# A change to a kernel

A Trainium2 kernel in raw Bass. Each change is traced through the code before it is run; then its result is given, and at the end why.

## The reference

~~~python
import numpy as np
import jax
import jax.numpy as jnp
def _softmax(x, axis=-1):
    return jax.nn.softmax(x, axis=axis)
def _gelu(x):
    return jax.nn.gelu(x, approximate=True)
def _silu(x):
    return jax.nn.silu(x)
def _sigmoid(x):
    return jax.nn.sigmoid(x)
def _layernorm(x, axis=-1, eps=1e-05):
    m = jnp.mean(x, axis=axis, keepdims=True)
    v = jnp.var(x, axis=axis, keepdims=True)
    return (x - m) / jnp.sqrt(v + eps)
def _scatter_add(tgt, idx, src, axis=0):
    return tgt.at[idx].add(src)
def _segment_sum(src, seg, n):
    return jax.ops.segment_sum(src, seg, n)
kernel_name = 'mk_cond_resid_d1_seqx_r4_9cdeb0'
def setup_inputs(seed: int=0):
    np.random.seed(seed)
    _w = jnp.asarray
    def _rec_inputs():
        import jax
        import jax.numpy as jnp
        _rk = jax.random.key(seed)
        x = -0.0003929 + 0.9999 * jax.random.normal(jax.random.fold_in(_rk, 1), (64, 64, 256), jnp.float32)
        _lenS = 64 - jax.random.randint(jax.random.fold_in(_rk, 7), (64,), 0, max(1, 64 // 4) + 1, jnp.int32)
        _lenS2 = 64 - jax.random.randint(jax.random.fold_in(_rk, 8), (64,), 0, max(1, 64 // 4) + 1, jnp.int32)
        itok_B_0_63 = jax.random.randint(jax.random.fold_in(_rk, 11), (64,), 0, 64, jnp.int32)
        return (x, itok_B_0_63)
    x, itok_B_0_63 = _rec_inputs()
    def _L0_cond_setup():
        import jax, jax.numpy as jnp
        import numpy as np
        NUM_CATEGORIES = 64
        INPUT_DIM = 256
        HIDDEN_DIM = 256
        B = 64
        S = 64
        key = jax.random.key(seed)
        kx, kc, kw = jax.random.split(key, 3)
        x = jax.random.normal(kx, (B, S, INPUT_DIM), dtype=jnp.float32)
        cat_ids = jax.random.randint(kc, (B,), 0, NUM_CATEGORIES, dtype=jnp.int32)
        W = 0.02 * jax.random.normal(kw, (NUM_CATEGORIES, INPUT_DIM, HIDDEN_DIM), dtype=jnp.float32)
        b = jnp.zeros((NUM_CATEGORIES, HIDDEN_DIM), dtype=jnp.float32)
        return {'x': x, 'cat_ids': cat_ids, 'W': W, 'b': b}
    _L0_cond_all = _L0_cond_setup()
    _L0_cond_in = {k: v for k, v in _L0_cond_all.items() if k in ('W', 'b')}
    del _L0_cond_all
    return {'x': x, 'itok_B_0_63': itok_B_0_63, 'L0_cond_W': _L0_cond_in['W'], 'L0_cond_b': _L0_cond_in['b']}
def reference(x, itok_B_0_63, L0_cond_W, L0_cond_b):
    import jax
    import jax.numpy as jnp
    def _L0_cond_ref(x, cat_ids, W, b):
        import jax, jax.numpy as jnp
        import numpy as np
        NUM_CATEGORIES = 64
        INPUT_DIM = 256
        HIDDEN_DIM = 256
        B = 64
        S = 64
        selected_W = W[cat_ids]
        selected_b = b[cat_ids]
        out = jnp.einsum('bsd,bdh->bsh', x, selected_W) + selected_b[:, None, :]
        return out
    x = x + _L0_cond_ref(x, itok_B_0_63, L0_cond_W, L0_cond_b)
    return x
_drawn_inputs = setup_inputs
def setup_inputs(seed=0):
    import zlib
    import numpy as np
    out = dict(_drawn_inputs(seed))
    spreads = {'L0_cond_b': (0.0, 0.1)}
    factors = {}
    for name, (base, spread) in spreads.items():
        noise = np.random.default_rng([zlib.crc32(name.encode()), seed]).standard_normal(out[name].shape)
        drawn = base * np.exp(spread * noise) if base else spread * noise
        out[name] = jnp.asarray(drawn.astype(out[name].dtype))
    for name, factor in factors.items():
        out[name] = (out[name] * factor).astype(out[name].dtype)
    return out
~~~

## The kernel

This version passes the check below.

~~~python
import concourse.bass as bass
from concourse import mybir
from contextlib import ExitStack
def conditional_residual(nc, x, cat_ids, w, bias, out):
    f32, bf16, i32 = mybir.dt.float32, mybir.dt.bfloat16, mybir.dt.int32
    ALU = mybir.AluOpType
    ACT = mybir.ActivationFunctionType
    P = 128
    B, S, D = x.shape
    C, _, H = w.shape
    E = D // P
    PAIR = P // S
    TILES = 2
    G = PAIR * TILES
    GROUPS = B // G
    RING = 4
    PASSES = GROUPS // RING
    PARTS = 3
    BAND = 32
    BANDS = B // BAND
    SLOTS = 2
    x_dram = x.rearrange("(g t b) s d -> g (b s) t d", t=TILES, b=PAIR)
    out_dram = out.rearrange("(g t b) s d -> g (b s) t d", t=TILES, b=PAIR)
    w_dram = w.rearrange("c (p e) h -> c p (e h)", e=E)
    ids_dram = cat_ids.rearrange("(o b) -> o b", o=1)
    with ExitStack() as ctx:
        def sb(name, shape, dt):
            return ctx.enter_context(nc.sbuf_tensor(name, shape, dt))
        def ps(name, shape, dt):
            return ctx.enter_context(nc.psum_tensor(name, shape, dt))
        def sem(name):
            return ctx.enter_context(nc.semaphore(name))
        w_sb = sb("w_sb", [P, C * E * H], f32)
        x_sb = sb("x_sb", [P, RING, TILES, D], f32)
        xt_sb = sb("xt_sb", [P, RING, TILES, E, P], f32)
        out_sb = sb("out_sb", [P, RING, TILES, H], f32)
        base_sb = sb("base_sb", [P, RING, TILES, H], f32)
        ids_all = sb("ids_all", [P, B], i32)
        ids_col = sb("ids_col", [B, 1], i32)
        first_row = sb("first_row", [1, B], i32)
        earlier = sb("earlier", [B, B], f32)
        repeats = sb("repeats", [B, B], bf16)
        ones_col = sb("ones_col", [B, 1], bf16)
        category = sb("category", [C, 1], f32)
        ident = sb("ident", [P, P], f32)
        table = sb("table", [C, H], f32)
        has_category = sb("has_category", [C, BANDS, PARTS, BAND], f32)
        rest = sb("rest", [PARTS * BAND, BANDS, H], f32)
        low = sb("low", [PARTS * BAND, BANDS, H], f32)
        mid = sb("mid", [PARTS * BAND, BANDS, H], bf16)
        bias_parts = sb("bias_parts", [PARTS * BAND, BANDS, H], bf16)
        own_rows = sb("own_rows", [PARTS * BAND, BAND, S], bf16)
        xt_ps = [ps(f"xt_ps{n}", [P, TILES, E, P], f32) for n in range(SLOTS)]
        bias_ps = [ps(f"bias_ps{n}", [P, TILES, H], f32) for n in range(SLOTS)]
        out_ps = [[ps(f"out_ps{n}_{b}", [S, TILES, H], f32) for b in range(PAIR)] for n in range(SLOTS)]
        ids_loaded = sem("ids_loaded")
        ids_col_loaded = sem("ids_col_loaded")
        table_loaded = sem("table_loaded")
        earlier_step = sem("earlier_step")
        ident_step = sem("ident_step")
        own_step = sem("own_step")
        category_made = sem("category_made")
        repeats_made = sem("repeats_made")
        counted = sem("counted")
        first_made = sem("first_made")
        has_category_made = sem("has_category_made")
        bias_gathered = sem("bias_gathered")
        split_step = sem("split_step")
        bias_split = sem("bias_split")
        x_loaded = [sem(f"x_loaded{k}") for k in range(RING)]
        w_loaded = [sem(f"w_loaded{n}") for n in range(RING * G)]
        transposed = sem("transposed")
        xt_ready = sem("xt_ready")
        bias_spread = sem("bias_spread")
        based = sem("based")
        multiplied = sem("multiplied")
        added = sem("added")
        stored = [sem(f"stored{k}") for k in range(RING)]
        block = ctx.enter_context(nc.Block())
        def passes(eng, body):
            body(0, first=True, last=False)
            with eng.Fori(1, PASSES - 1) as i:
                body(i, first=False, last=False)
            body(PASSES - 1, first=False, last=True)
        def values(eng, row, start, n, top):
            return nc.values_load_multi_w_load_instructions(
                row[0:1, bass.ds(start, n)], engines=[eng.engine], min_val=0, max_val=top,
                skip_runtime_bounds_check_because="category numbers are below C by the reference's contract")[1]
        @block.sync
        def _(sp):
            sp.dma_start(ids_all[:, :], ids_dram.to_broadcast([P, B])).then_inc(ids_loaded, 16)
            sp.dma_start(ids_col[:, :], cat_ids.rearrange("(b o) -> b o", o=1)).then_inc(ids_col_loaded, 16)
            def load_w(n, cat, cond):
                sp.dma_start(w_sb[:, bass.ds(cat * (E * H), E * H)], w_dram[bass.ds(cat, 1)].rearrange("c p f -> (c p) f"),
                             **cond).then_inc(w_loaded[n], 16)
            def load_ws(k, start, reuse):
                cats = values(sp, ids_all, start, G, C - 1)
                firsts = values(sp, first_row, start, G, 1)
                for n in range(G):
                    slot = k * G + n
                    if reuse is not None:
                        sp.wait_ge(w_loaded[slot], 16 * reuse)
                    load_w(slot, cats[n], {"cond": firsts[n]})
            sp.wait_ge(ids_loaded, 16)
            cat0 = values(sp, ids_all, 0, 1, C - 1)[0]
            load_w(0, cat0, {})
            for k in range(1, RING):
                sp.dma_start(x_sb[:, k], x_dram[k]).then_inc(x_loaded[k], 16)
            sp.wait_ge(first_made, 1)
            cats = values(sp, ids_all, 1, G - 1, C - 1)
            firsts = values(sp, first_row, 1, G - 1, 1)
            for n in range(1, G):
                load_w(n, cats[n - 1], {"cond": firsts[n - 1]})
            for k in range(1, RING):
                load_ws(k, k * G, None)
            def body(i, first, last):
                if last:
                    return
                for k in range(RING):
                    load_ws(k, (i + 1) * (RING * G) + k * G, i + 1)
                    sp.wait_ge(added, PAIR * (i * RING + k + 1))
                    sp.dma_start(x_sb[:, k], x_dram[bass.ds((i + 1) * RING + k, 1)].rearrange("g p t d -> (g p) t d")).then_inc(x_loaded[k], 16)
            passes(sp, body)
        @block.scalar
        def _(act):
            act.dma_start(x_sb[:, 0], x_dram[0]).then_inc(x_loaded[0], 16)
            act.dma_start(table[:, :], bias).then_inc(table_loaded, 16)
            def copy_xt(i, k, first):
                act.wait_ge(transposed, i * RING + k + 1)
                if not first:
                    act.wait_ge(multiplied, (i - 1) * RING + k + 1)
                nc.scalar.activation(xt_sb[:, k], xt_ps[k % SLOTS][:], ACT.Copy).then_inc(xt_ready, 1)
            copy_xt(0, 0, True)
            def body(i, first, last):
                for k in range(RING):
                    if k < RING - 1:
                        copy_xt(i, k + 1, first)
                    elif not last:
                        copy_xt(i + 1, 0, False)
                    act.wait_ge(added, PAIR * (i * RING + k + 1))
                    act.dma_start(out_dram[bass.ds(i * RING + k, 1)].rearrange("g p t d -> (g p) t d"), out_sb[:, k]).then_inc(stored[k], 16)
            passes(act, body)
            for k in range(RING):
                act.wait_ge(stored[k], 16 * PASSES)
        @block.gpsimd
        def _(pool):
            nc.gpsimd.memset(earlier[:], 1.0).then_inc(earlier_step, 1)
            nc.gpsimd.memset(ident[:], 0.0).then_inc(ident_step, 1)
            nc.gpsimd.iota(category[:], pattern=[[0, 1]], base=0, channel_multiplier=1,
                           allow_small_or_imprecise_dtypes=True).then_inc(category_made, 1)
            nc.gpsimd.memset(own_rows[:], 0.0).then_inc(own_step, 1)
            pool.wait_ge(earlier_step, 1)
            nc.gpsimd.affine_select(out=earlier[:], in_=earlier[:], compare_op=ALU.is_gt, fill=0.0, base=0,
                                    pattern=[[1, B]], channel_multiplier=-1).then_inc(earlier_step, 1)
            pool.wait_ge(ident_step, 1)
            nc.gpsimd.affine_select(out=ident[:], in_=ident[:], compare_op=ALU.not_equal, fill=1.0, base=0,
                                    pattern=[[-1, P]], channel_multiplier=1).then_inc(ident_step, 1)
            pool.wait_ge(ident_step, 2)
            for part in range(PARTS):
                pool.wait_ge(own_step, part + 1)
                rows = own_rows[part * BAND:(part + 1) * BAND]
                nc.gpsimd.affine_select(out=rows, in_=rows, compare_op=ALU.not_equal, fill=1.0, base=0,
                                        pattern=[[-1, BAND], [0, S]], channel_multiplier=1).then_inc(own_step, 1)
        @block.vector
        def _(dve):
            nc.vector.memset(ones_col[:], 1.0)
            dve.wait_ge(earlier_step, 2)
            dve.wait_ge(ids_loaded, 16)
            dve.wait_ge(ids_col_loaded, 16)
            nc.vector.scalar_tensor_tensor(out=repeats[:], in0=ids_all[0:B, :], scalar=ids_col[:, 0:1], in1=earlier[:],
                                           op0=ALU.is_equal, op1=ALU.mult).then_inc(repeats_made, 1)
            dve.wait_ge(category_made, 1)
            for part in range(PARTS):
                last = nc.vector.tensor_scalar(has_category[:, :, part, :], ids_all[0:C, :].rearrange("c (n b) -> c n b", b=BAND),
                                               category[:, 0:1], None, ALU.is_equal)
            last.then_inc(has_category_made, 1)
            dve.wait_ge(counted, 1)
            nc.vector.tensor_scalar(first_row[:], out_ps[1][0][0:1, 0, 0:B], 0.0, None, ALU.is_equal).then_inc(first_made, 1)
            dve.wait_ge(bias_gathered, 1)
            nc.vector.tensor_copy(bias_parts[:], bias_ps[1][0:PARTS * BAND]).then_inc(split_step, 1)
            dve.wait_ge(split_step, 1)
            nc.vector.tensor_tensor(rest[:], bias_ps[1][0:PARTS * BAND], bias_parts[:], ALU.subtract).then_inc(split_step, 1)
            dve.wait_ge(split_step, 2)
            nc.vector.tensor_copy(mid[:], rest[:]).then_inc(split_step, 1)
            dve.wait_ge(split_step, 3)
            nc.vector.tensor_tensor(low[:], rest[:], mid[:], ALU.subtract).then_inc(split_step, 1)
            nc.vector.tensor_copy(bias_parts[BAND:2 * BAND], mid[BAND:2 * BAND])
            dve.wait_ge(split_step, 4)
            nc.vector.tensor_copy(bias_parts[2 * BAND:3 * BAND], low[2 * BAND:3 * BAND]).then_inc(bias_split, 1)
            def add_base(i, k, first):
                dve.wait_ge(bias_spread, i * RING + k + 1)
                nc.vector.tensor_tensor(base_sb[:, k], bias_ps[k % SLOTS][:], x_sb[:, k], ALU.add).then_inc(based, 1)
            add_base(0, 0, True)
            def body(i, first, last):
                for k in range(RING):
                    if k < RING - 1:
                        add_base(i, k + 1, first)
                    elif not last:
                        add_base(i + 1, 0, False)
                    dve.wait_ge(multiplied, i * RING + k + 1)
                    dve.wait_ge(based, i * RING + k + 1)
                    if not first:
                        dve.wait_ge(stored[k], 16 * i)
                    for b in range(PAIR):
                        rows = slice(b * S, (b + 1) * S)
                        nc.vector.tensor_tensor(out_sb[rows, k], out_ps[k % SLOTS][b][:], base_sb[rows, k], ALU.add).then_inc(added, 1)
            passes(dve, body)
        @block.tensor
        def _(pe):
            def prepare(i, k, first):
                g = i * RING + k
                early = first and k < SLOTS
                pe.wait_ge(x_loaded[k], 16 * (i + 1))
                if not early:
                    pe.wait_ge(xt_ready, g - SLOTS + 1)
                for t in range(TILES):
                    for e in range(E):
                        last = nc.tensor.transpose(xt_ps[k % SLOTS][:, t, e, :], x_sb[:, k, t, e::E], ident[:])
                last.then_inc(transposed, 1)
                if not early:
                    pe.wait_ge(based, g - SLOTS + 1)
                for t in range(TILES):
                    tile = g * TILES + t
                    band, at = tile // (BAND // PAIR), tile % (BAND // PAIR)
                    last = nc.tensor.matmul(bias_ps[k % SLOTS][:, t, :], own_rows[:, bass.ds(at * PAIR, PAIR), :],
                                            bias_parts[:, band, :], start=True, stop=True)
                last.then_inc(bias_spread, 1)
            def products(i, k, first):
                g = i * RING + k
                cats = values(pe, ids_all, g * G, G, C - 1)
                if not (first and k < SLOTS):
                    pe.wait_ge(added, PAIR * (g - SLOTS + 1))
                pe.wait_ge(xt_ready, g + 1)
                for t in range(TILES):
                    for b in range(PAIR):
                        n = t * PAIR + b
                        pe.wait_ge(w_loaded[k * G + n], 16 * (i + 1))
                        for e in range(E):
                            last = nc.tensor.matmul(out_ps[k % SLOTS][b][:, t, :], xt_sb[:, k, t, e, b * S:(b + 1) * S],
                                                    w_sb[:, bass.ds(cats[n] * (E * H) + e * H, H)],
                                                    start=(e == 0), stop=(e == E - 1))
                last.then_inc(multiplied, 1)
            pe.wait_ge(repeats_made, 1)
            nc.tensor.matmul(out_ps[1][0][0:1, 0, 0:B], ones_col[:], repeats[:], start=True, stop=True).then_inc(counted, 1)
            pe.wait_ge(has_category_made, 1)
            pe.wait_ge(table_loaded, 16)
            for n in range(BANDS):
                last = nc.tensor.matmul(bias_ps[1][0:PARTS * BAND, n, :], has_category[:, n].rearrange("c p b -> c (p b)"), table[:],
                                        start=True, stop=True)
            last.then_inc(bias_gathered, 1)
            pe.wait_ge(ident_step, 2)
            pe.wait_ge(own_step, 1 + PARTS)
            pe.wait_ge(bias_split, 1)
            pe.wait_ge(ids_loaded, 16)
            prepare(0, 0, True)
            def body(i, first, last):
                for k in range(RING):
                    if k < RING - 1:
                        prepare(i, k + 1, first)
                    elif not last:
                        prepare(i + 1, 0, False)
                    products(i, k, first)
            passes(pe, body)
_INS = ["x", "itok_B_0_63", "L0_cond_W", "L0_cond_b"]
def kernel(**inputs):
    import numpy as np
    import concourse.bacc as bacc
    from concourse import mybir as mb
    from concourse.bass_utils import run_bass_kernel_spmd
    nc = bacc.Bacc("TRN2", target_bir_lowering=False, num_devices=1)
    arrays, args = {}, []
    for name in _INS:
        a = np.ascontiguousarray(inputs[name])
        arrays[f"in_{name}"] = a
        args.append(nc.dram_tensor(f"in_{name}", a.shape, mb.dt.from_np(a.dtype), kind="ExternalInput").ap())
    shape, dtype = inputs["x"].shape, np.dtype("float32")
    out = nc.dram_tensor("out", shape, mb.dt.from_np(dtype), kind="ExternalOutput").ap()
    conditional_residual(nc, *args, out)
    return run_bass_kernel_spmd(nc, [arrays], core_ids=[0]).results[0]["out"]
~~~

## The check

Each version is built for the chip and then run in the instruction-level simulator with its race detector on. The run must end, and the outputs must be finite and agree with the reference within bounds. A version can fail by a data race, a semaphore race, a deadlock, NaN or inf, wrong values, a read of memory that it has not written, or a refusal by the build. The simulator fills memory that was never written with NaN and refuses most reads of bytes that still belong to an earlier tile. The race detector takes semaphore waits and drains, with what follows from them, as order. Queue order serves between TensorE's matmuls and transposes, except in the row-tile case below; on another engine it does not order a compute instruction's write after an earlier compute instruction's read, whatever the distance. It also counts as data races, when nothing orders them, two engines on one PSUM bank and 32-partition quadrant, reads included; two matmuls from different row tiles of one tiling mode into one bank and quadrant; and two Pool instructions in which different Q7 cores both read or both write the same 16 partitions, the cores being counted from each operand's start partition. A wait on an engine's compute instruction covers its earlier compute instructions. Most reads of SBUF or PSUM bytes last written under another tensor's name are refused, padding included.

## Change 1, to the kernel above

~~~diff
--- before.py
+++ after.py
@@ -15,14 +15,13 @@
     GROUPS = B // G
     RING = 4
     PASSES = GROUPS // RING
+    SLOTS = 2
     PARTS = 3
     BAND = 32
     BANDS = B // BAND
-    SLOTS = 2
     x_dram = x.rearrange("(g t b) s d -> g (b s) t d", t=TILES, b=PAIR)
     out_dram = out.rearrange("(g t b) s d -> g (b s) t d", t=TILES, b=PAIR)
     w_dram = w.rearrange("c (p e) h -> c p (e h)", e=E)
-    ids_dram = cat_ids.rearrange("(o b) -> o b", o=1)
     with ExitStack() as ctx:
         def sb(name, shape, dt):
             return ctx.enter_context(nc.sbuf_tensor(name, shape, dt))
@@ -31,17 +30,19 @@
         def sem(name):
             return ctx.enter_context(nc.semaphore(name))
         w_sb = sb("w_sb", [P, C * E * H], f32)
+        w_ring = sb("w_ring", [P, SLOTS, G, E, H], f32)
         x_sb = sb("x_sb", [P, RING, TILES, D], f32)
         xt_sb = sb("xt_sb", [P, RING, TILES, E, P], f32)
         out_sb = sb("out_sb", [P, RING, TILES, H], f32)
-        base_sb = sb("base_sb", [P, RING, TILES, H], f32)
-        ids_all = sb("ids_all", [P, B], i32)
+        ids_all = sb("ids_all", [C, B], i32)
         ids_col = sb("ids_col", [B, 1], i32)
         first_row = sb("first_row", [1, B], i32)
+        after = sb("after", [B, B], f32)
         earlier = sb("earlier", [B, B], f32)
         repeats = sb("repeats", [B, B], bf16)
         ones_col = sb("ones_col", [B, 1], bf16)
         category = sb("category", [C, 1], f32)
+        off_diagonal = sb("off_diagonal", [P, P], f32)
         ident = sb("ident", [P, P], f32)
         table = sb("table", [C, H], f32)
         has_category = sb("has_category", [C, BANDS, PARTS, BAND], f32)
@@ -49,17 +50,22 @@
         low = sb("low", [PARTS * BAND, BANDS, H], f32)
         mid = sb("mid", [PARTS * BAND, BANDS, H], bf16)
         bias_parts = sb("bias_parts", [PARTS * BAND, BANDS, H], bf16)
+        off_band = sb("off_band", [PARTS * BAND, BAND], f32)
         own_rows = sb("own_rows", [PARTS * BAND, BAND, S], bf16)
         xt_ps = [ps(f"xt_ps{n}", [P, TILES, E, P], f32) for n in range(SLOTS)]
-        bias_ps = [ps(f"bias_ps{n}", [P, TILES, H], f32) for n in range(SLOTS)]
-        out_ps = [[ps(f"out_ps{n}_{b}", [S, TILES, H], f32) for b in range(PAIR)] for n in range(SLOTS)]
+        out_ps = [ps(f"out_ps{n}", [P, TILES, H], f32) for n in range(RING)]
+        count_ps = ps("count_ps", [1, 512], f32)
+        gather_ps = ps("gather_ps", [PARTS * BAND, BANDS, H], f32)
         ids_loaded = sem("ids_loaded")
         ids_col_loaded = sem("ids_col_loaded")
         table_loaded = sem("table_loaded")
-        earlier_step = sem("earlier_step")
-        ident_step = sem("ident_step")
-        own_step = sem("own_step")
+        after_made = sem("after_made")
+        off_diagonal_made = sem("off_diagonal_made")
+        off_band_made = sem("off_band_made")
         category_made = sem("category_made")
+        earlier_made = sem("earlier_made")
+        ident_made = sem("ident_made")
+        own_rows_made = sem("own_rows_made")
         repeats_made = sem("repeats_made")
         counted = sem("counted")
         first_made = sem("first_made")
@@ -69,102 +75,110 @@
         bias_split = sem("bias_split")
         x_loaded = [sem(f"x_loaded{k}") for k in range(RING)]
         w_loaded = [sem(f"w_loaded{n}") for n in range(RING * G)]
+        w_copied = [sem("w_copied_by_act"), sem("w_copied_by_dve")]
         transposed = sem("transposed")
         xt_ready = sem("xt_ready")
-        bias_spread = sem("bias_spread")
-        based = sem("based")
         multiplied = sem("multiplied")
         added = sem("added")
         stored = [sem(f"stored{k}") for k in range(RING)]
         block = ctx.enter_context(nc.Block())
-        def passes(eng, body):
-            body(0, first=True, last=False)
+        def passes(eng, ahead, finish):
+            def one(i, first, last):
+                for k in range(RING):
+                    if k < RING - 1:
+                        ahead(i, k + 1, first)
+                    elif not last:
+                        ahead(i + 1, 0, False)
+                    finish(i, k, first)
+            ahead(0, 0, True)
+            one(0, True, False)
             with eng.Fori(1, PASSES - 1) as i:
-                body(i, first=False, last=False)
-            body(PASSES - 1, first=False, last=True)
+                one(i, False, False)
+            one(PASSES - 1, False, True)
         def values(eng, row, start, n, top):
             return nc.values_load_multi_w_load_instructions(
                 row[0:1, bass.ds(start, n)], engines=[eng.engine], min_val=0, max_val=top,
                 skip_runtime_bounds_check_because="category numbers are below C by the reference's contract")[1]
+        def slot(cat):
+            return w_sb[:, bass.ds(cat * (E * H), E * H)]
+        def copy_weights(eng, copy, mine, i, k, first):
+            cats = values(eng, ids_all, (i * RING + k) * G, G, C - 1)
+            if not (first and k < SLOTS):
+                eng.wait_ge(multiplied, i * RING + k - SLOTS + 1)
+            for n in range(G):
+                eng.wait_ge(w_loaded[k * G + n], 16 * (i + 1))
+                if n % 2 == mine:
+                    copy(w_ring[:, k % SLOTS, n].rearrange("p e h -> p (e h)"), slot(cats[n])).then_inc(w_copied[mine], 1)
         @block.sync
         def _(sp):
-            sp.dma_start(ids_all[:, :], ids_dram.to_broadcast([P, B])).then_inc(ids_loaded, 16)
+            sp.dma_start(ids_all[:, :], cat_ids.rearrange("(o b) -> o b", o=1).to_broadcast([C, B])).then_inc(ids_loaded, 16)
             sp.dma_start(ids_col[:, :], cat_ids.rearrange("(b o) -> b o", o=1)).then_inc(ids_col_loaded, 16)
-            def load_w(n, cat, cond):
-                sp.dma_start(w_sb[:, bass.ds(cat * (E * H), E * H)], w_dram[bass.ds(cat, 1)].rearrange("c p f -> (c p) f"),
-                             **cond).then_inc(w_loaded[n], 16)
-            def load_ws(k, start, reuse):
-                cats = values(sp, ids_all, start, G, C - 1)
-                firsts = values(sp, first_row, start, G, 1)
-                for n in range(G):
-                    slot = k * G + n
-                    if reuse is not None:
-                        sp.wait_ge(w_loaded[slot], 16 * reuse)
-                    load_w(slot, cats[n], {"cond": firsts[n]})
-            sp.wait_ge(ids_loaded, 16)
-            cat0 = values(sp, ids_all, 0, 1, C - 1)[0]
-            load_w(0, cat0, {})
             for k in range(1, RING):
                 sp.dma_start(x_sb[:, k], x_dram[k]).then_inc(x_loaded[k], 16)
+            def load_weights(k, n, cat, **cond):
+                sp.dma_start(slot(cat), w_dram[bass.ds(cat, 1)].rearrange("c p f -> (c p) f"), **cond).then_inc(w_loaded[k * G + n], 16)
+            sp.wait_ge(ids_loaded, 16)
+            load_weights(0, 0, values(sp, ids_all, 0, 1, C - 1)[0])
             sp.wait_ge(first_made, 1)
-            cats = values(sp, ids_all, 1, G - 1, C - 1)
-            firsts = values(sp, first_row, 1, G - 1, 1)
-            for n in range(1, G):
-                load_w(n, cats[n - 1], {"cond": firsts[n - 1]})
-            for k in range(1, RING):
-                load_ws(k, k * G, None)
-            def body(i, first, last):
-                if last:
-                    return
+            for k in range(RING):
+                cats = values(sp, ids_all, k * G, G, C - 1)
+                firsts = values(sp, first_row, k * G, G, 1)
+                for n in range(G):
+                    if (k, n) != (0, 0):
+                        load_weights(k, n, cats[n], cond=firsts[n])
+            def load_next_pass(i, k):
+                cats = values(sp, ids_all, ((i + 1) * RING + k) * G, G, C - 1)
+                firsts = values(sp, first_row, ((i + 1) * RING + k) * G, G, 1)
+                for n in range(G):
+                    sp.wait_ge(w_loaded[k * G + n], 16 * (i + 1))
+                    load_weights(k, n, cats[n], cond=firsts[n])
+                sp.wait_ge(added, i * RING + k + 1)
+                sp.dma_start(x_sb[:, k], x_dram[bass.ds((i + 1) * RING + k, 1)].rearrange("g p t d -> (g p) t d")).then_inc(x_loaded[k], 16)
+            with sp.Fori(0, PASSES - 1) as i:
                 for k in range(RING):
-                    load_ws(k, (i + 1) * (RING * G) + k * G, i + 1)
-                    sp.wait_ge(added, PAIR * (i * RING + k + 1))
-                    sp.dma_start(x_sb[:, k], x_dram[bass.ds((i + 1) * RING + k, 1)].rearrange("g p t d -> (g p) t d")).then_inc(x_loaded[k], 16)
-            passes(sp, body)
+                    load_next_pass(i, k)
         @block.scalar
         def _(act):
             act.dma_start(x_sb[:, 0], x_dram[0]).then_inc(x_loaded[0], 16)
             act.dma_start(table[:, :], bias).then_inc(table_loaded, 16)
-            def copy_xt(i, k, first):
+            def copy(dst, src):
+                return nc.scalar.activation(dst, src, ACT.Copy)
+            def ahead(i, k, first):
                 act.wait_ge(transposed, i * RING + k + 1)
                 if not first:
                     act.wait_ge(multiplied, (i - 1) * RING + k + 1)
-                nc.scalar.activation(xt_sb[:, k], xt_ps[k % SLOTS][:], ACT.Copy).then_inc(xt_ready, 1)
-            copy_xt(0, 0, True)
-            def body(i, first, last):
-                for k in range(RING):
-                    if k < RING - 1:
-                        copy_xt(i, k + 1, first)
-                    elif not last:
-                        copy_xt(i + 1, 0, False)
-                    act.wait_ge(added, PAIR * (i * RING + k + 1))
-                    act.dma_start(out_dram[bass.ds(i * RING + k, 1)].rearrange("g p t d -> (g p) t d"), out_sb[:, k]).then_inc(stored[k], 16)
-            passes(act, body)
+                copy(xt_sb[:, k], xt_ps[k % SLOTS][:]).then_inc(xt_ready, 1)
+                if first and k == 0:
+                    act.wait_ge(ids_loaded, 16)
+                copy_weights(act, copy, 0, i, k, first)
+            def finish(i, k, first):
+                act.wait_ge(added, i * RING + k + 1)
+                act.dma_start(out_dram[bass.ds(i * RING + k, 1)].rearrange("g p t d -> (g p) t d"), out_sb[:, k]).then_inc(stored[k], 16)
+            passes(act, ahead, finish)
             for k in range(RING):
                 act.wait_ge(stored[k], 16 * PASSES)
         @block.gpsimd
         def _(pool):
-            nc.gpsimd.memset(earlier[:], 1.0).then_inc(earlier_step, 1)
-            nc.gpsimd.memset(ident[:], 0.0).then_inc(ident_step, 1)
-            nc.gpsimd.iota(category[:], pattern=[[0, 1]], base=0, channel_multiplier=1,
-                           allow_small_or_imprecise_dtypes=True).then_inc(category_made, 1)
-            nc.gpsimd.memset(own_rows[:], 0.0).then_inc(own_step, 1)
-            pool.wait_ge(earlier_step, 1)
-            nc.gpsimd.affine_select(out=earlier[:], in_=earlier[:], compare_op=ALU.is_gt, fill=0.0, base=0,
-                                    pattern=[[1, B]], channel_multiplier=-1).then_inc(earlier_step, 1)
-            pool.wait_ge(ident_step, 1)
-            nc.gpsimd.affine_select(out=ident[:], in_=ident[:], compare_op=ALU.not_equal, fill=1.0, base=0,
-                                    pattern=[[-1, P]], channel_multiplier=1).then_inc(ident_step, 1)
-            pool.wait_ge(ident_step, 2)
+            def count(out, columns, step, multiplier):
+                return nc.gpsimd.iota(out, pattern=[[step, columns]], base=0, channel_multiplier=multiplier,
+                                      allow_small_or_imprecise_dtypes=True)
+            count(off_diagonal[:], P, -1, 1).then_inc(off_diagonal_made, 1)
+            count(after[:], B, 1, -1).then_inc(after_made, 1)
+            count(category[:], 1, 0, 1).then_inc(category_made, 1)
             for part in range(PARTS):
-                pool.wait_ge(own_step, part + 1)
-                rows = own_rows[part * BAND:(part + 1) * BAND]
-                nc.gpsimd.affine_select(out=rows, in_=rows, compare_op=ALU.not_equal, fill=1.0, base=0,
-                                        pattern=[[-1, BAND], [0, S]], channel_multiplier=1).then_inc(own_step, 1)
+                if part == 0:
+                    pool.wait_ge(category_made, 1)
+                else:
+                    pool.wait_ge(off_band_made, part)
+                count(off_band[part * BAND:(part + 1) * BAND, :], BAND, -1, 1).then_inc(off_band_made, 1)
         @block.vector
         def _(dve):
             nc.vector.memset(ones_col[:], 1.0)
-            dve.wait_ge(earlier_step, 2)
+            dve.wait_ge(off_diagonal_made, 1)
+            nc.vector.tensor_scalar(ident[:], off_diagonal[:], 0.0, None, ALU.is_equal).then_inc(ident_made, 1)
+            dve.wait_ge(after_made, 1)
+            nc.vector.tensor_scalar(earlier[:], after[:], 0.0, None, ALU.is_gt).then_inc(earlier_made, 1)
+            dve.wait_ge(earlier_made, 1)
             dve.wait_ge(ids_loaded, 16)
             dve.wait_ge(ids_col_loaded, 16)
             nc.vector.scalar_tensor_tensor(out=repeats[:], in0=ids_all[0:B, :], scalar=ids_col[:, 0:1], in1=earlier[:],
@@ -175,11 +189,14 @@
                                                category[:, 0:1], None, ALU.is_equal)
             last.then_inc(has_category_made, 1)
             dve.wait_ge(counted, 1)
-            nc.vector.tensor_scalar(first_row[:], out_ps[1][0][0:1, 0, 0:B], 0.0, None, ALU.is_equal).then_inc(first_made, 1)
+            nc.vector.tensor_scalar(first_row[:], count_ps[0:1, 0:B], 0.0, None, ALU.is_equal).then_inc(first_made, 1)
+            dve.wait_ge(off_band_made, PARTS)
+            nc.vector.tensor_scalar(own_rows[:], off_band[:].unsqueeze(2).to_broadcast([PARTS * BAND, BAND, S]),
+                                    0.0, None, ALU.is_equal).then_inc(own_rows_made, 1)
             dve.wait_ge(bias_gathered, 1)
-            nc.vector.tensor_copy(bias_parts[:], bias_ps[1][0:PARTS * BAND]).then_inc(split_step, 1)
+            nc.vector.tensor_copy(bias_parts[:], gather_ps[:]).then_inc(split_step, 1)
             dve.wait_ge(split_step, 1)
-            nc.vector.tensor_tensor(rest[:], bias_ps[1][0:PARTS * BAND], bias_parts[:], ALU.subtract).then_inc(split_step, 1)
+            nc.vector.tensor_tensor(rest[:], gather_ps[:], bias_parts[:], ALU.subtract).then_inc(split_step, 1)
             dve.wait_ge(split_step, 2)
             nc.vector.tensor_copy(mid[:], rest[:]).then_inc(split_step, 1)
             dve.wait_ge(split_step, 3)
@@ -187,80 +204,57 @@
             nc.vector.tensor_copy(bias_parts[BAND:2 * BAND], mid[BAND:2 * BAND])
             dve.wait_ge(split_step, 4)
             nc.vector.tensor_copy(bias_parts[2 * BAND:3 * BAND], low[2 * BAND:3 * BAND]).then_inc(bias_split, 1)
-            def add_base(i, k, first):
-                dve.wait_ge(bias_spread, i * RING + k + 1)
-                nc.vector.tensor_tensor(base_sb[:, k], bias_ps[k % SLOTS][:], x_sb[:, k], ALU.add).then_inc(based, 1)
-            add_base(0, 0, True)
-            def body(i, first, last):
-                for k in range(RING):
-                    if k < RING - 1:
-                        add_base(i, k + 1, first)
-                    elif not last:
-                        add_base(i + 1, 0, False)
-                    dve.wait_ge(multiplied, i * RING + k + 1)
-                    dve.wait_ge(based, i * RING + k + 1)
-                    if not first:
-                        dve.wait_ge(stored[k], 16 * i)
-                    for b in range(PAIR):
-                        rows = slice(b * S, (b + 1) * S)
-                        nc.vector.tensor_tensor(out_sb[rows, k], out_ps[k % SLOTS][b][:], base_sb[rows, k], ALU.add).then_inc(added, 1)
-            passes(dve, body)
+            def ahead(i, k, first):
+                copy_weights(dve, nc.vector.tensor_copy, 1, i, k, first)
+            def finish(i, k, first):
+                dve.wait_ge(multiplied, i * RING + k + 1)
+                if not first:
+                    dve.wait_ge(stored[k], 16 * i)
+                nc.vector.tensor_tensor(out_sb[:, k], out_ps[k][:], x_sb[:, k], ALU.add).then_inc(added, 1)
+            passes(dve, ahead, finish)
         @block.tensor
         def _(pe):
-            def prepare(i, k, first):
+            def ahead(i, k, first):
                 g = i * RING + k
-                early = first and k < SLOTS
                 pe.wait_ge(x_loaded[k], 16 * (i + 1))
-                if not early:
+                if not (first and k < SLOTS):
                     pe.wait_ge(xt_ready, g - SLOTS + 1)
                 for t in range(TILES):
                     for e in range(E):
                         last = nc.tensor.transpose(xt_ps[k % SLOTS][:, t, e, :], x_sb[:, k, t, e::E], ident[:])
                 last.then_inc(transposed, 1)
-                if not early:
-                    pe.wait_ge(based, g - SLOTS + 1)
+                if first and k == 0:
+                    pe.wait_ge(own_rows_made, 1)
+                    pe.wait_ge(bias_split, 1)
+                if not first:
+                    pe.wait_ge(added, (i - 1) * RING + k + 1)
                 for t in range(TILES):
                     tile = g * TILES + t
                     band, at = tile // (BAND // PAIR), tile % (BAND // PAIR)
-                    last = nc.tensor.matmul(bias_ps[k % SLOTS][:, t, :], own_rows[:, bass.ds(at * PAIR, PAIR), :],
-                                            bias_parts[:, band, :], start=True, stop=True)
-                last.then_inc(bias_spread, 1)
-            def products(i, k, first):
+                    nc.tensor.matmul(out_ps[k][:, t, :], own_rows[:, bass.ds(at * PAIR, PAIR), :], bias_parts[:, band, :],
+                                     start=(t == 0), stop=False, skip_group_check=True)
+            def finish(i, k, first):
                 g = i * RING + k
-                cats = values(pe, ids_all, g * G, G, C - 1)
-                if not (first and k < SLOTS):
-                    pe.wait_ge(added, PAIR * (g - SLOTS + 1))
                 pe.wait_ge(xt_ready, g + 1)
                 for t in range(TILES):
-                    for b in range(PAIR):
-                        n = t * PAIR + b
-                        pe.wait_ge(w_loaded[k * G + n], 16 * (i + 1))
-                        for e in range(E):
-                            last = nc.tensor.matmul(out_ps[k % SLOTS][b][:, t, :], xt_sb[:, k, t, e, b * S:(b + 1) * S],
-                                                    w_sb[:, bass.ds(cats[n] * (E * H) + e * H, H)],
-                                                    start=(e == 0), stop=(e == E - 1))
+                    for half in range(2):
+                        pe.wait_ge(w_copied[half], g * TILES + t + 1)
+                    for e in range(E):
+                        for b in range(PAIR):
+                            last = nc.tensor.matmul(out_ps[k][b * S:(b + 1) * S, t, :], xt_sb[:, k, t, e, b * S:(b + 1) * S],
+                                                    w_ring[:, k % SLOTS, t * PAIR + b, e, :],
+                                                    start=False, stop=(e == E - 1), skip_group_check=True)
                 last.then_inc(multiplied, 1)
             pe.wait_ge(repeats_made, 1)
-            nc.tensor.matmul(out_ps[1][0][0:1, 0, 0:B], ones_col[:], repeats[:], start=True, stop=True).then_inc(counted, 1)
+            nc.tensor.matmul(count_ps[0:1, 0:B], ones_col[:], repeats[:], start=True, stop=True).then_inc(counted, 1)
             pe.wait_ge(has_category_made, 1)
             pe.wait_ge(table_loaded, 16)
             for n in range(BANDS):
-                last = nc.tensor.matmul(bias_ps[1][0:PARTS * BAND, n, :], has_category[:, n].rearrange("c p b -> c (p b)"), table[:],
-                                        start=True, stop=True)
+                last = nc.tensor.matmul(gather_ps[:, n, :], has_category[:, n].rearrange("c p b -> c (p b)"), table[:],
+                                        start=(n == 0), stop=True, skip_group_check=True)
             last.then_inc(bias_gathered, 1)
-            pe.wait_ge(ident_step, 2)
-            pe.wait_ge(own_step, 1 + PARTS)
-            pe.wait_ge(bias_split, 1)
-            pe.wait_ge(ids_loaded, 16)
-            prepare(0, 0, True)
-            def body(i, first, last):
-                for k in range(RING):
-                    if k < RING - 1:
-                        prepare(i, k + 1, first)
-                    elif not last:
-                        prepare(i + 1, 0, False)
-                    products(i, k, first)
-            passes(pe, body)
+            pe.wait_ge(ident_made, 1)
+            passes(pe, ahead, finish)
 _INS = ["x", "itok_B_0_63", "L0_cond_W", "L0_cond_b"]
 def kernel(**inputs):
     import numpy as np
~~~

### Trace

1. The diff in order.
 - Constants: `SLOTS` moves; `ids_dram` goes.
 - SBUF: adds `w_ring`, `after`, `off_diagonal`, `off_band`; drops `base_sb`; `ids_all` becomes `[C, B]`.
 - PSUM: `bias_ps` and the paired `out_ps` become four `out_ps` of `[P, TILES, H]`, plus `count_ps` and `gather_ps`.
 - Semaphores: step semaphores become `*_made`; `w_copied` is new; `bias_spread` and `based` go.
 - `passes` takes `ahead`/`finish`; `copy_weights` is new on ScalarE and VectorE.
 - sync: one `Fori(0, PASSES - 1)`, with `added` counted once per group.
 - scalar and vector: weight copies; one add per group.
 - gpsimd: iotas only. VectorE makes `ident`, `earlier`, `own_rows`.
 - tensor: bias, then products, accumulate in one bank; products read `w_ring`.

2. Sizes: B=64, S=64, D=H=256, C=64, E=2, G=4, GROUPS=16, PASSES=4. SBUF per partition: `w_sb` 131072, `w_ring` 2*4*2*256*4 = 16384, three rings of 8192 = 24576, sum 172032. The small tensors add roughly 14.5 KB, giving about 186.5 KB against 208 KiB. PSUM: `xt_ps` 2 banks, `out_ps` 4, `count_ps` 512*4 = 2048 bytes so 1, `gather_ps` 2*256*4 = 2048 so 1. Eight exactly; it fits.

3. Pool. Do different Q7 cores write the same 16 partitions without order? `off_diagonal`, `after`, `category` all start at partition 0, so core k stays on its own partitions. `off_band` part 1 starts at 32, so cores 0 and 1 write partitions that cores 2 and 3 wrote for `off_diagonal`. Part 0 has `pool.wait_ge(category_made, 1)`, which covers the earlier iotas; part 1 waits `off_band_made` 1 and part 2 waits 2. Each increment follows the preceding wait. Closed.

4. Iota values. `off_diagonal` is p - c, zero on the diagonal, so `is_equal` gives the identity. `after` is c - p, and `is_gt` keeps c > p, as the removed select did. `off_band` restarts its channel count per 32-row slice, like the removed select with base 0, giving r - c per part. `own_rows` broadcasts that with step 0 over S, a read only. VectorE waits `off_diagonal_made`, `after_made` and `off_band_made >= 3`; `earlier_made` guards the read by `repeats`. PE waits `ident_made`, `own_rows_made` and `bias_split`. `ones_col` is covered by `repeats_made`, a later VectorE instruction. The kept `category_made` wait serves `has_category`.

5. Accumulation. Does `start=(t == 0)` lose or keep stale data? The t=0 bias matmul writes all 128 partitions with start. The Trainium skill (PSUM) states that this clears the bits of the whole 2 KiB bank on the quadrants written. Columns 256..511 are then clear, so t=1 with `start=False` overwrites, in later passes too. Products write partitions 0..63 and 64..127 with `start=False`; the bits are set, so they add onto the bias. Each half and t gets e=0 and e=1 once. No second start intervenes in that bank. `gather_ps` works likewise: n=0 clears quadrants 0..2, n=1 overwrites its columns.

6. Operand legality. Product output `out_ps[k][b * S:(b + 1) * S, t, :]` starts at partition 0 or 64 with M=64, a valid column tile by the TensorE page of the Trainium skill. K is 128, so both use the full row span. The bias matmul has K=96, needing all four row groups as one tile. No two smaller row tiles meet in a bank, and queue order serves between them. Lengths are 256 fp32 columns. Weight copies are 512 contiguous fp32 at an element-aligned dynamic offset. VectorE's add has one PSUM input; no pair of SBUF tensor inputs starts in different quadrants.

7. Who has written `slot(cats[n])` when it is copied? Only the first occurrence of a category is loaded. An engine copying item n has waited on `w_loaded` for every item up to n, because the wait stands outside `if n % 2 == mine`. Group 0 item 3 on VectorE has waited on slots 0..3; repeats from earlier groups were waited on in earlier calls. Closed for both engines. A slot is never rewritten. The skipped load keeps its increment, on which the passing kernel's PE waits also depended.
 SP waits `w_loaded >= 16*(i+1)` before reusing that semaphore, so two DMAs never fill one count. `(0,0)` is loaded once, excluded by `if (k, n) != (0, 0)`. ScalarE waits `ids_loaded` before its first `values`; VectorE waited earlier; SP waits `first_made` before `first_row`.

8. `w_ring` counts. Each engine increments twice per group. For group g, t=0 needs n=0 (ScalarE) and n=1 (VectorE): both at `2g+1`. t=1 needs n=2 and n=3: `2g+2`. Group 0: 1, 2; group 6: 13, 14; group 15: 31, 32. Matches. Overwrite of slot `k % 2` at group g waits `multiplied >= g-1`, meaning group g-2 is finished: g=2 waits 1, g=15 waits 14. RING is even, so k%2 equals g%2.

9. `xt` and PSUM reuse. Transposes of g wait `xt_ready >= g-1`, so the slot's ScalarE read is over. Rewriting `xt_sb[:, k]` waits `multiplied >= (i-1)*4+k+1`. Bias into `out_ps[k]` waits `added >= (i-1)*4+k+1`: at (1,0) 1, at (3,3) 12, so VectorE's read of that bank is over. VectorE reads only after `multiplied >= g+1`. ScalarE reads only `xt_ps`. No two engines share a bank at once; `count_ps` and `gather_ps` are read after `counted` and `bias_gathered`.

10. `x_sb` and output. VectorE's add has no `x_loaded` wait, but `multiplied` follows PE's own `x_loaded` wait, so the load is ordered. The reload waits `added`, which follows the add and, through `multiplied`, the transposes. `out_sb[:, k]` rewrite waits `stored[k] >= 16*i`; the store waits `added`, so stores on one semaphore do not overlap.

11. Deadlock? PE order: a0, a1, f0, a2, f1, a3, f2, a(1,0), f3. f0 needs weight copies 0, made in `ahead(0,0)`; these need w items 1..3, which need `first_made`, done in VectorE's preamble. PE issues the count and gather before `passes`, so that preamble finishes. VectorE a1 needs no `multiplied`; f0 needs 1; a2 needs 1; a(1,0) needs 3, and PE's f2 precedes its own a(1,0). PE's a(1,0) needs `x_loaded[0]` 32, for which SP needs `added` 1 only. ScalarE's f0 wants `added` 1, met after VectorE f0. Pass 1 repeats this; in the last pass `last` skips the next group, and SP's loop i=0..2 loads passes 1..3. `added` ends at 16, `stored` at 64. No cycle.

12. Forecast. No fault was found. The riskiest new access is the t=1 bias write with `start=False` in `out_ps[k]`, closed by the t=0 matmul's `start=(t == 0)` over all four quadrants of that bank, with the `added` wait before it. What remains is builder acceptance of the column-tiled fp32 outputs and of dynamic reads on two more engines, where nothing printed speaks against them. A pass is expected.

Verdict before the run: it passes the check (chance of passing: 84 in 100).

### Result

The version passed the check.

## Why change 1 passed

A near version failed with a data race:

~~~text
RaceCondition: Serialization hazard (Pool instruction with Q7 core 2 writing SBUF partitions 32-47 then Pool instruction with Q7 core 0 writing SBUF partitions 32-47): the earlier instruction is Pool instruction #8 and engine Pool is only synchronized with Pool instructions through #4 when the current instruction issues; two Q7 cores both reading, or both writing, the same 16 SBUF partitions at the same time can corrupt data and hang the Pool engine (seen on trn2 hardware). Make the Pool engine wait for the earlier instruction's completion before it issues the current one.
Earlier instruction:
[cut]
~~~

From that version to this one:

~~~diff
--- before.py
+++ after.py
@@ -167,4 +167,8 @@
             count(category[:], 1, 0, 1).then_inc(category_made, 1)
             for part in range(PARTS):
+                if part == 0:
+                    pool.wait_ge(category_made, 1)
+                else:
+                    pool.wait_ge(off_band_made, part)
                 count(off_band[part * BAND:(part + 1) * BAND, :], BAND, -1, 1).then_inc(off_band_made, 1)
         @block.vector
~~~

The easiest place to break is the three `off_band` iotas on Pool. Each writes a 32-row slice, and the Q7 cores are counted from the slice's start. Part 1 starts at 32, so core 0 writes partitions 32-47. `off_diagonal`, `after` and `category` start at 0, so there core 2 writes those partitions. Two cores then write the same 16 partitions in different tensors. The message calls this a hazard, and the check's text states the same rule; the GPSIMD skill page adds that consecutive Pool instructions are no barrier between cores.

`pool.wait_ge(category_made, 1)` orders part 0 behind the three earlier iotas, since a wait on an engine's compute instruction covers its earlier compute instructions. `pool.wait_ge(off_band_made, part)` then orders parts 1 and 2, at values 1 and 2.

The near version lacks exactly these lines. Its message has core 2, then core 0, on 32-47, with Pool synchronized only through #4. In the printed Pool block only part 1 starts at 32, so it is the later instruction, and only the three start-0 iotas put core 2 on 32-47, so #8 is one of them; the part of the message shown does not say which.

The shared accumulation bank also holds: `start=(t == 0)` clears the whole bank's bits on all four quadrants (PSUM skill page), so t=1 overwrites and the products add onto the bias.

On a chip. No chip run of this version is shown, and a pass in the simulator leaves that open.

The trace in hindsight. The forecast was right. Step 3 decided it: it counted the cores from the slice start, found the conflict at 32, and closed it with the waits that the near version lacks.

Step 11 is false in "SP needs `added` 1 only": before that load SP also passes `sp.wait_ge(w_loaded[k * G + n], 16 * (i + 1))` for n = 0 to 3, each at 16, which the first loads meet.

One point rested on a guess: step 6's K=96 matmul "needing all four row groups". As for step 7's skipped load that "keeps its increment", the kernel before the change, whose PE waits need that increment, passes the check. The result settles, for the checker only, these uses and step 12's doubts about column-tiled fp32 outputs and dynamic reads on ScalarE and VectorE.

To carry over. When Pool instructions are split into slices with different start partitions, count the Q7 cores from each slice's start and check that a wait or an explicit drain separates any two instructions in which different cores write the same 16 partitions, even in different tensors.
